# A change to a kernel

A Trainium2 kernel in raw Bass. Each change is traced through the code before it is run; then its result is given, and at the end why.

## The inputs

The reference program's inputs, by name, type and shape:

~~~text
L0_attn_x: float32 [2, 4096, 256]
L0_attn_Wq: float32 [256, 256]
L0_attn_Wk: float32 [256, 256]
L0_attn_Wv: float32 [256, 256]
L0_attn_Walpha: float32 [256, 16]
L0_attn_Wbeta: float32 [256, 16]
L0_attn_A_log: float32 [16]
L0_attn_dt_bias: float32 [16]
L0_attn_Wgate: float32 [256, 256]
L0_attn_Wout: float32 [256, 256]
L0_attn_rms_w: float32 [16]
L0_ffn_gate_w: float32 [32, 256]
L0_ffn_gate_b: float32 [32]
L0_ffn_w1: float32 [32, 257, 1024]
L0_ffn_w2: float32 [32, 1025, 256]
L0_c: float32 [2, 256]
L0_wmod: float32 [256, 1536]
L1_attn_q_w: float32 [256, 256]
L1_attn_q_b: float32 [256]
L1_attn_k_w: float32 [256, 256]
L1_attn_k_b: float32 [256]
L1_attn_v_w: float32 [256, 256]
L1_attn_v_b: float32 [256]
L1_attn_pk_w: float32 [256, 256]
L1_attn_pk_b: float32 [256]
L1_attn_pv_w: float32 [256, 256]
L1_attn_pv_b: float32 [256]
L1_ffn_gate_w: float32 [12, 256]
L1_ffn_expert_bias: float32 [12]
L1_ffn_w1: float32 [8, 512, 256]
L1_ffn_w2: float32 [8, 256, 512]
L1_c: float32 [2, 256]
L1_wmod: float32 [256, 1536]
~~~

## The kernel

This version passes the check below. Parts that the changes do not touch are left out, as marked.

~~~python
import concourse.bass as bass
from concourse import mybir
from concourse.alu_op_type import AluOpType as ALU
from contextlib import ExitStack
F32 = mybir.dt.float32
ACT = mybir.ActivationFunctionType
AX = mybir.AxisListType
AP = bass.AP
BATCH, SEQ, DIM = 2, 4096, 256
TOKENS = BATCH * SEQ
P = 128
HALVES = DIM // P
HEADS, HEAD = 16, 16
CHUNK = 16
GROUPS = TOKENS // (P * CHUNK)
GROUPS_PER_BATCH = GROUPS // BATCH
CHUNKS = TOKENS // CHUNK
MODS = 6 * DIM
MOD_SA, MOD_CA, MOD_GA, MOD_SB, MOD_CB, MOD_GB = range(6)
START = 1
def at(signals):
    return signals + START
class Semaphores:
# ... lines 24 to 29 left out
    def from_zero(self, name):
        self.unstarted.append(self.nc.alloc_semaphore(self.prefix + name))
        return self.unstarted[-1]
# ... lines 33 to 38 left out
            def _(sync):
                for s in self.all:
                    sync.sem_inc(s, START)
class Chain:
    def __init__(self, engine, sem, start=0):
        self.engine, self.sem, self.start, self.steps = engine, sem, start, 0
        self.last = (sem, start)
# ... lines 46 to 49 left out
        self.last = (self.sem, self.start + self.steps)
        return instruction.then_inc(self.sem, 1)
    def tell(self, instruction, sem, value):
        self.last = (sem, value)
# ... lines 54 to 62 left out
def build_modulation(nc, d):
    with ExitStack() as ctx:
        sb = lambda name, shape: ctx.enter_context(nc.sbuf_tensor(name, shape, F32))
        sem = Semaphores(nc, ctx, "")
        c_raw = sb("mod_c", [P, 2, HALVES * BATCH])
        c_silu = sb("mod_c_silu", [P, 2, HALVES * BATCH])
        weights = sb("mod_weights", [P, 2, HALVES, MODS])
# ... lines 70 to 93 left out
            def _(act):
                act.wait_ge(loaded, at(64))
                act.activation(c_silu[:, :, :], c_raw[:, :, :], ACT.Silu).then_inc(silued, 1)
                act.wait_ge(multiplied, at(1))
                for l in range(2):
                    ins = act.copy(rows[:, l, :], out_ps[:, l, 0:MODS])
                    ins.then_inc(copied, 1)
            @block.tensor
            def _(pe):
                pe.wait_ge(silued, at(1))
                for l in range(2):
                    for n in range(MODS // 512):
                        for k in range(HALVES):
                            mm = pe.matmul(out_ps[:, l, n * 512:(n + 1) * 512], c_silu[:, l, k * BATCH:(k + 1) * BATCH],
                                           weights[:, l, k, n * 512:(n + 1) * 512], start=(k == 0), stop=(k == HALVES - 1))
                mm.then_inc(multiplied, 1)
# ... lines 110 to 146 left out
def layernorm_scale(vec, seq, x, moments, scale_shift, tiles, rooted, rooted_value, out=None):
# ... lines 148 to 154 left out
def layernorm_steps(vec, seq, x, stats, moments, scale_shift, tiles, rooted, rooted_value, variances_ready, variances_value, out=None):
    layernorm_moments(vec, seq, x, stats, moments, scale_shift, tiles, variances_ready, variances_value)
    layernorm_scale(vec, seq, x, moments, scale_shift, tiles, rooted, rooted_value, out)
PROJ = 4 * DIM + 2 * HEADS
# ... lines 159 to 168 left out
def build_delta_chunks(nc, d, gamma_last):
# ... lines 170 to 172 left out
    with ExitStack() as ctx:
        sb = lambda name, shape: ctx.enter_context(nc.sbuf_tensor(name, shape, F32))
        ps = lambda name, shape: ctx.enter_context(nc.psum_tensor(name, shape, F32))
        sem = Semaphores(nc, ctx, "dc_")
        weights = sb("dc_weights", [P, HALVES, PROJ])
        ident = sb("dc_ident", [P, P])
# ... lines 179 to 197 left out
        last = sb("dc_last", [P, HEADS, HEAD])
# ... lines 199 to 226 left out
        with nc.Block() as block:
# ... lines 228 to 275 left out
            def _(pe):
                pe.wait_ge(consts, at(80))
                def turn(g, n):
# ... lines 279 to 542 left out
def build_state_scan(nc, d, gamma_last):
    N = TILE_CHUNKS
    with ExitStack() as ctx:
        sb = lambda name, shape: ctx.enter_context(nc.sbuf_tensor("ss_" + name, shape, F32))
        ps = lambda name, shape: ctx.enter_context(nc.psum_tensor("ss_" + name, shape, F32))
        sem = Semaphores(nc, ctx, "ss_")
        both = range(2)
        ident = sb("ident", [P, P])
# ... lines 551 to 587 left out
        with nc.Block() as block:
# ... lines 589 to 622 left out
            def _(pe):
                pe.wait_ge(consts, at(32))
                def turn(tile, i, pair):
# ... lines 626 to 718 left out
def build_delta_outputs(nc, d):
# ... lines 720 to 723 left out
    with ExitStack() as ctx:
        sb = lambda name, shape: ctx.enter_context(nc.sbuf_tensor("do_" + name, shape, F32))
        ps = lambda name, shape: ctx.enter_context(nc.psum_tensor("do_" + name, shape, F32))
        sem = Semaphores(nc, ctx, "do_")
        ident = sb("ident", [P, P])
        w_out = sb("w_out", [P, HALVES, DIM])
        rms_w = sb("rms_w", [P, HEAD])
        both = range(2)
# ... lines 732 to 743 left out
        y_ps = [ps(f"y_ps{i}", [P, 512]) for i in range(2)]
# ... lines 745 to 750 left out
        with nc.Block() as block:
# ... lines 752 to 777 left out
            def _(act):
                with act.Fori(0, GROUPS // 2) as r:
                    for parity in both:
                        g = r * 2 + parity
                        act.wait_ge(rows_in[parity], at((r + 1) * 48))
                        act.activation(gate[parity][:, :, :], gate[parity][:, :, :], ACT.Silu).then_inc(gate_silu, 1)
                        act.wait_ge(rms_ready, at(g + 1))
                        act.activation(rms[:, 1, :], rms[:, 0, :], ACT.Sqrt).then_inc(rms_rooted, 1)
                        for j in range(T):
                            act.wait_ge(turned, at(g * T + j + 1))
                            act.wait_ge(projected, at(g * T + j - 1 if j >= 2 else g * T))
                            act.copy(flat(oT[j % 2][:, :, :]), tr_ps[j % 2][:, 0:2 * P]).then_inc(oT_ready, 1)
            @block.gpsimd
            def _(pool):
                pool.wait_ge(consts, at(48))
                with pool.Fori(0, GROUPS // 2) as r:
                    for parity in both:
                        g = r * 2 + parity
                        pool.wait_ge(gate_silu, at(g + 1))
                        rows = gate[parity][:, :, :].rearrange("p t (h e) -> p (t h) e", e=HEAD)
                        pool.tensor_tensor(rows, rows, rms_w[:, :].unsqueeze(1).broadcast_to([P, T * HEADS, HEAD]), ALU.mult).then_inc(gate_scaled, 1)
# ... lines 799 to 872 left out
EXPERTS, TOP, HIDDEN = 32, 8, 1024
HC = HIDDEN // P
def build_token_choice(nc, d, merged, chosen):
    T = CHUNK
    VEC_STEPS = 41
    with ExitStack() as ctx:
        sb = lambda name, shape: ctx.enter_context(nc.sbuf_tensor("tc_" + name, shape, F32))
        ps = lambda name, shape: ctx.enter_context(nc.psum_tensor("tc_" + name, shape, F32))
        sem = Semaphores(nc, ctx, "tc_")
        ident = sb("ident", [P, P])
# ... lines 883 to 885 left out
        both = range(2)
# ... lines 887 to 900 left out
        consts, order, var_ready, rooted, h_ready, turned, hT_ready = map(sem, (
            "consts", "order", "var_ready", "rooted", "h_ready", "turned", "hT_ready"))
        routed, logits_out, peak_ready, exp_done, chosen_ready, chosen_turned, chosen_copied, summed, merged_out = map(sem, (
# ... lines 904 to 907 left out
        with nc.Block() as block:
            @block.sync
            def _(sync):
                sync.dma_start(ident[:, :], d["ident"]).then_inc(consts, 16)
                sync.dma_start(gate_w[:, :, :], d["gate0_wT"].rearrange("(k p) n -> p k n", p=P)).then_inc(consts, 16)
                sync.dma_start(gate_b[:, :], d["gate0_b"]).then_inc(consts, 16)
                for g in range(GROUPS):
                    i = g % 2
                    if g >= 2:
                        sync.wait_ge(turned, at((g - 1) * T))
                    sync.dma_start(flat(hm[i][:, :, :]), chunk_rows(d["x1"], g)).then_inc(rows_in[i], 16)
                    for n, m in enumerate((MOD_SB, MOD_CB)):
                        sync.dma_start(mod[i][:, n, :], mod_row(d, 0, g, m)).then_inc(rows_in[i], 16)
# ... lines 921 to 963 left out
            def _(act):
                act.wait_ge(consts, at(48))
                with act.Fori(0, GROUPS // 2) as r:
                    for parity in both:
# ... lines 968 to 970 left out
                        for j in range(T):
                            act.wait_ge(turned, at(g * T + j + 1))
                            act.wait_ge(routed, at(g * T + j - 1 if j >= 2 else g * T))
                            act.copy(flat(hT[j % 2][:, :, :]), tr_ps[j % 2][:, 0:2 * P]).then_inc(hT_ready, 1)
# ... lines 975 to 983 left out
                for n in range(GROUPS):
                    act.wait_ge(chosen_turned, at(n + 1))
                    act.copy(chosen_T[:, n * T:(n + 1) * T, :].rearrange("p t e -> p (t e)"), ch_ps[n % 2][:, :]).then_inc(chosen_copied, 1)
                act.wait_ge(summed, at(1))
                for b in range(BATCH):
                    for k in range(HALVES):
                        act.copy(merged[:, k, :, b], mg_ps[:, b, k, :]).then_inc(merged_out, 1)
# ... lines 991 to 1022 left out
def build_experts(nc, d, merged, expert_out):
    DEPTH = 4
    with ExitStack() as ctx:
        sb = lambda name, shape: ctx.enter_context(nc.sbuf_tensor("ex_" + name, shape, F32))
        ps = lambda name, shape: ctx.enter_context(nc.psum_tensor("ex_" + name, shape, F32))
        sem = Semaphores(nc, ctx, "ex_")
        ident = sb("ident", [P, P])
        w1 = [sb(f"w1_{i}", [P, HALVES, HIDDEN]) for i in range(DEPTH)]
        w2 = [sb(f"w2_{i}", [P, HC, DIM]) for i in range(DEPTH)]
# ... lines 1032 to 1036 left out
        rows_ready, rows_turned, picked_ready = map(sem, ("rows_ready", "rows_turned", "picked_ready"))
        passed = sem("passed")
# ... lines 1039 to 1043 left out
        consts, w1_done, h_ready, gelu_ready, w2_done, outs_ready, outs_turned, finished = map(sem, (
# ... lines 1045 to 1047 left out
        ROUNDS = EXPERTS // DEPTH
        sem.start()
        with nc.Block() as block:
            @block.sync
            def _(sync):
                sync.dma_start(ident[:, :], d["ident"]).then_inc(consts, 16)
                sync.dma_start(w1_bias[:, :, :], d["w1_bias"]).then_inc(consts, 16)
                sync.dma_start(w2_bias[:, :], d["w2_all"][:, HIDDEN, :]).then_inc(consts, 16)
                def load_w1(e, i):
                    sync.dma_start(w1[i][:, :, :], d["w1_all"][bass.ds(e, 1), 0:DIM, :].rearrange("a (k p) n -> (a p) k n", p=P)).then_inc(w1_in[i], 16)
                def load_w2(e, i):
                    sync.dma_start(w2[i][:, :, :], d["w2_all"][bass.ds(e, 1), 0:HIDDEN, :].rearrange("a (p c) n -> (a p) c n", p=P)).then_inc(w2_in[i], 16)
# ... lines 1060 to 1072 left out
            def _(pe):
                pe.wait_ge(consts, at(48))
                with pe.Fori(0, ROUNDS) as r:
                    for i in range(DEPTH + 2):
# ... lines 1077 to 1086 left out
                        if 0 < i <= DEPTH:
# ... lines 1088 to 1090 left out
                            pe.sem_inc(passed, 1)
# ... lines 1092 to 1103 left out
            def _(act):
                with act.Fori(0, ROUNDS) as r:
                    for i in range(DEPTH):
                        act.wait_ge(w1_done, at(r * DEPTH + i - 1 if i >= 2 else r * DEPTH))
                        act.copy(picked[:, i % 2, :, :], merged[:, :, bass.ds(r * DEPTH + i, 1), :].rearrange("p k a b -> p k (a b)")).then_inc(picked_ready, 1)
                    for i in range(DEPTH):
                        act.wait_ge(h_ready, at(r * DEPTH + i + 1))
                        act.wait_ge(w2_done, at(r * DEPTH + i - 1 if i >= 2 else r * DEPTH))
                        act.activation(gelu[i % 2][:, :, :], hidden[i % 2][:, :, :], ACT.Gelu).then_inc(gelu_ready, 1)
            @block.vector
            def _(vec):
                vec.wait_ge(consts, at(48))
                with vec.Fori(0, ROUNDS) as r:
                    for i in range(DEPTH + 2):
# ... lines 1118 to 1121 left out
                        if 0 < i <= DEPTH:
# ... lines 1123 to 1125 left out
                            vec.tensor_tensor(hidden[n % 2][:, :, :], h_ps[n % 2][:, :, :],
                                              spread(w1_bias[:, bass.ds(r * DEPTH + n, 1), :].rearrange("p a c -> p (a c)"), BATCH), ALU.add).then_inc(h_ready, 1)
                        if i > 1:
                            n = i - 2
                            vec.wait_ge(w2_done, at(r * DEPTH + n + 1))
                            vec.tensor_copy(outs[:, bass.ds(r * DEPTH + n, 1), :].rearrange("b a f -> b (a f)"), o_ps[n % 2][:, :]).then_inc(outs_ready, 1)
# ... lines 1132 to 1135 left out
def build_scatter(nc, d, chosen, expert_out):
    T = CHUNK
    with ExitStack() as ctx:
        sb = lambda name, shape: ctx.enter_context(nc.sbuf_tensor("sc_" + name, shape, F32))
        ps = lambda name, shape: ctx.enter_context(nc.psum_tensor("sc_" + name, shape, F32))
        sem = Semaphores(nc, ctx, "sc_")
        x = [sb(f"x{i}", [P, T, DIM]) for i in range(2)]
        gb = [sb(f"gb{i}", [P, DIM]) for i in range(2)]
        weights = [sb(f"weights{i}", [EXPERTS, P * T]) for i in range(2)]
        outs = [sb(f"outs{i}", [EXPERTS, DIM]) for i in range(2)]
        gated = [sb(f"gated{i}", [P, 2, DIM]) for i in range(2)]
        y_ps = [ps(f"y_ps{i}", [P, 2, DIM]) for i in range(2)]
        copied, summed, y_used, x_ready = map(sem, ("copied", "summed", "y_used", "x_ready"))
# ... lines 1149 to 1151 left out
        ROUNDS = GROUPS // 2
        sem.start()
        with nc.Block() as block:
            @block.sync
            def _(sync):
                with sync.Fori(0, ROUNDS) as r:
                    for i in range(2):
                        g = r * 2 + i
                        sync.wait_ge(x_out[i], at(r * 16))
                        sync.dma_start(flat(x[i][:, :, :]), chunk_rows(d["x1"], g)).then_inc(rows_in[i], 16)
                        sync.dma_start(gb[i][:, :], mod_row(d, 0, g, MOD_GB)).then_inc(rows_in[i], 16)
                    for i in range(2):
                        g = r * 2 + i
                        sync.wait_ge(x_ready, at((g + 1) * PAIRS_OF_TILES))
                        sync.dma_start(chunk_rows(d["x2"], g), flat(x[i][:, :, :])).then_inc(x_out[i], 16)
                for i in range(2):
                    sync.wait_ge(x_out[i], at(ROUNDS * 16))
            @block.scalar
            def _(act):
                with act.Fori(0, ROUNDS) as r:
                    for i in range(2):
                        g = r * 2 + i
                        act.wait_ge(summed, at(r * 2 * PAIRS_OF_TILES))
                        act.copy(weights[i][:, :], chosen[:, :, :].rearrange("e b s -> e (b s)")[:, bass.ds(g * (P * T), P * T)]).then_inc(copied, 1)
                        act.copy(outs[i][:, :], expert_out[:, bass.ds(r, 1), :].rearrange("e b f -> e (b f)")).then_inc(copied, 1)
            @block.tensor
            def _(pe):
                with pe.Fori(0, ROUNDS) as r:
                    for i in range(2):
                        g = r * 2 + i
                        pe.wait_ge(copied, at((g + 1) * 2))
                        for jj in range(PAIRS_OF_TILES):
                            n = g * PAIRS_OF_TILES + jj
                            pe.wait_ge(y_used, at(n - 1 if jj >= 2 else g * PAIRS_OF_TILES))
                            for s in range(2):
                                j = jj * 2 + s
                                mm = pe.matmul(y_ps[jj % 2][:, s, :], weights[i][:, j:P * T:T], outs[i][:, :], start=True, stop=True)
                            mm.then_inc(summed, 1)
            @block.vector
            def _(vec):
                with vec.Fori(0, ROUNDS) as r:
                    for i in range(2):
                        g = r * 2 + i
                        vec.wait_ge(rows_in[i], at((r + 1) * 32))
                        for jj in range(PAIRS_OF_TILES):
                            n = g * PAIRS_OF_TILES + jj
                            vec.wait_ge(summed, at(n + 1))
                            vec.tensor_tensor(gated[jj % 2][:, :, :], y_ps[jj % 2][:, :, :], gb[i][:, :].unsqueeze(1).broadcast_to([P, 2, DIM]), ALU.mult).then_inc(y_used, 1)
                            vec.wait_ge(y_used, at(n + 1))
                            vec.tensor_tensor(x[i][:, jj * 2:jj * 2 + 2, :], x[i][:, jj * 2:jj * 2 + 2, :], gated[jj % 2][:, :, :], ALU.add).then_inc(x_ready, 1)
# ... lines 1202 to 1206 left out
ALL_STEPS = BATCH * STEPS
NEG = -1e30
TAKEN = -3e38
FFN_EXPERTS, ALL_EXPERTS, DFF = 8, 12, 512
FC = DFF // P
TILES = TOKENS // P
PICKS = 2
SLOT_TILES = PICKS * TILES + FFN_EXPERTS
# ... lines 1215 to 1232 left out
def build_window_attention(nc, d, logits):
# ... lines 1234 to 1237 left out
    with ExitStack() as ctx:
        sb = lambda name, shape, dt=F32: ctx.enter_context(nc.sbuf_tensor("wa_" + name, shape, dt))
        ps = lambda name, shape: ctx.enter_context(nc.psum_tensor("wa_" + name, shape, F32))
        sem = Semaphores(nc, ctx, "wa_")
        ident = sb("ident", [P, P])
# ... lines 1243 to 1251 left out
        both = range(2)
# ... lines 1253 to 1288 left out
        consts, cleared, order, var_ready, rooted, h_ready = map(sem, ("consts", "cleared", "order", "var_ready", "rooted", "h_ready"))
        h_in, x_in, x_out = ([sem(f"{n}{i}") for i in both] for n in ("h_in", "x_in", "x_out"))
        turned, hT_ready, wide_done, wide_out, carried, v_done, v_used, o_done, o_used = map(sem, (
            "turned", "hT_ready", "wide_done", "wide_out", "carried", "v_done", "v_used", "o_done", "o_used"))
        products_ready, scored, sc_used, rest_ready, exp_done, near_done, probs_ready, probs_turned, probs_T_ready, x_ready = map(sem, (
            "products_ready", "scored", "sc_used", "rest_ready", "exp_done", "near_done", "probs_ready", "probs_turned", "probs_T_ready", "x_ready"))
        passed = sem("passed")
        CONSTS = 16 * 15
        CLEARED = 8
        var3_ready, rooted3, h3_ready, h3_out, h3_turned, h3T_ready, routed, logits_used, zeros_ready, zeroed = map(sem, (
            "var3_ready", "rooted3", "h3_ready", "h3_out", "h3_turned", "h3T_ready", "routed", "logits_used", "zeros_ready", "zeroed"))
        sem.start()
        with nc.Block() as block:
            @block.sync
            def _(sync):
                for tile, name in ((ident, "ident"), (ones, "ones"), (means, "means"), (nears, "nears"), (col_bias, "col_bias"),
                                   (band, "band"), (keep, "keep")):
# ... lines 1306 to 1344 left out
            def _(pe):
                pe.wait_ge(consts, at(CONSTS))
                pe.wait_ge(cleared, at(CLEARED))
                def turn(it, i):
# ... lines 1349 to 1446 left out
            def _(act):
# ... lines 1448 to 1455 left out
                def copy_h3(it):
                    for n in range(NT // 2):
                        act.wait_ge(h3_turned, at(it * (NT // 2) + n + 1))
                        act.copy(h3T[:, :, n * 2 * P:(n + 1) * 2 * P], tr_ps[:, :].rearrange("p (k t) -> p k t", k=HALVES)).then_inc(h3T_ready, 1)
                def copy_turned(it):
                    for n in range(NT // 2):
                        act.wait_ge(turned, at(it * (NT // 2) + n + 1))
                        act.copy(hT[:, :, n * 2 * P:(n + 1) * 2 * P], tr_ps[:, :].rearrange("p (k t) -> p k t", k=HALVES)).then_inc(hT_ready, 1)
                def carry(it, i):
                    act.copy(phT[:, :, 0:1], phT[:, :, STEP:STEP + 1]).then_inc(carried, 1)
                    act.copy(kT[i][:, :, 0:WINDOW], kT[1 - i][:, :, STEP:STEP + WINDOW]).then_inc(carried, 1)
# ... lines 1467 to 1482 left out
                def step(it, i, r, front, norm):
# ... lines 1484 to 1490 left out
                    for j in range(NT):
                        act.wait_ge(probs_turned, at(it * NT + j + 1))
                        act.copy(probs_T[j % 2][:, :, :].rearrange("p c q -> p (c q)"), pt_ps[:, 0:2 * P]).then_inc(probs_T_ready, 1)
# ... lines 1494 to 1505 left out
                for n in range(SLOT_TILES // ZERO_TILES):
                    rows = d["xs"][n * ZERO_TILES * P:(n + 1) * ZERO_TILES * P, :]
# ... lines 1508 to 1517 left out
                act.wait_ge(zeroed, at(SLOT_TILES // ZERO_TILES * 16))
# ... lines 1519 to 1534 left out
            def _(vec):
# ... lines 1536 to 1539 left out
                vec.sem_inc(cleared, 1)
# ... lines 1541 to 1566 left out
                def take_logits(seq, it):
                    vec.wait_ge(routed, at(it + 1))
                    seq.tell(vec.tensor_tensor(logits[:, bass.ds(it * NT, NT), :], v_ps[1][:, 0:NT * ALL_EXPERTS].rearrange("p (n e) -> p n e", n=NT),
                                               gate_b[:, :].unsqueeze(1).broadcast_to([P, NT, ALL_EXPERTS]), ALU.add), logits_used, it + 1)
                def step(it, n, r, front, norm):
# ... lines 1572 to 1574 left out
                    def choose(j):
                        i = j
                        mask = band[:, bass.ds(it, 1), :].rearrange("p a c -> p (a c)") if j == 0 else band[:, 1, :]
# ... lines 1578 to 1581 left out
                        vec.sem_inc(passed, 1)
                        seq.done(vec.max(top[i][:, 0, :], scores[i][:, :]))
                        seq.wait()
                        vec.sem_inc(passed, 1)
                        seq.done(vec.match_replace(rest[i][:, 0, :], top[i][:, 0, :], scores[i][:, :], TAKEN))
                        seq.wait()
                        vec.sem_inc(passed, 1)
# ... lines 1589 to 1593 left out
                        vec.sem_inc(passed, 1)
                        seq.tell(vec.match_replace(rest[i][:, 1, :], top[i][:, 1, :], rest[i][:, 0, :], TAKEN), rest_ready, it * NT + j + 1)
                    def weigh(j):
# ... lines 1597 to 1605 left out
                        if j == 0:
                            seq.wait()
                            seq.done(vec.tensor_tensor(one[j][:, INV:INV + 1], one[j][:, INV:INV + 1], keep[:, bass.ds(it, 1)], ALU.mult))
# ... lines 1609 to 1649 left out
                last = ALL_STEPS - 1
                seq = Chain(vec, order, ALL_STEPS * VEC_STEPS - SCALE_STEPS)
                vec.wait_ge(var3_ready, at(ALL_STEPS))
                normalize_x(seq, last, 1)
                take_logits(seq, last)
                vec.wait_ge(logits_used, at(ALL_STEPS))
def slot_rows(dram, tile):
    return dram.rearrange("(n p) f -> n p f", p=P)[bass.ds(tile, 1)].rearrange("a p f -> (a p) f")
def build_slots(nc, d, route):
    E = FFN_EXPERTS
    logits, shares, pass_w, slots, tile_expert = (route[n] for n in ("logits", "shares", "pass_w", "slots", "tile_expert"))
    with ExitStack() as ctx:
        sb = lambda name, shape, dt=F32: ctx.enter_context(nc.sbuf_tensor("sl_" + name, shape, dt))
        ps = lambda name, shape: ctx.enter_context(nc.psum_tensor("sl_" + name, shape, F32))
        sem = Semaphores(nc, ctx, "sl_")
        before = sb("before", [P, P])
        ones = sb("ones", [P, P])
        tile_starts = sb("tile_starts", [P, TILES])
        slot_tiles = sb("slot_tiles", [P, SLOT_TILES])
# ... lines 1669 to 1685 left out
        passed_ends = sb("passed_ends", [P, SLOT_TILES, E - 1])
        expert_f = sb("expert_f", [P, SLOT_TILES])
        rank_ps = ps("rank_ps", [P, TILES, E])
        total_ps = ps("total_ps", [P, TILES, E])
        consts, order, either_ready, counted, gap_ready, gap_exp, found = map(sem, (
            "consts", "order", "either_ready", "counted", "gap_ready", "gap_exp", "found"))
        sem.start()
        with nc.Block() as block:
            @block.sync
            def _(sync):
                sync.dma_start(before[:, :], d["before"]).then_inc(consts, 16)
                sync.dma_start(ones[:, :], d["ones_square"]).then_inc(consts, 16)
                sync.dma_start(tile_starts[:, :], d["tile_starts"]).then_inc(consts, 16)
                sync.dma_start(slot_tiles[:, :], d["slot_tiles"]).then_inc(consts, 16)
                sync.dma_start(numbers[:, :], d["numbers"]).then_inc(consts, 16)
            @block.scalar
            def _(act):
                act.wait_ge(gap_ready, at(1))
                act.activation(gap[:, 1, :], gap[:, 0, :], ACT.Exp).then_inc(gap_exp, 1)
            @block.tensor
            def _(pe):
                pe.wait_ge(consts, at(80))
                pe.wait_ge(either_ready, at(1))
                pe.matmul(rank_ps[:, :, :], before[:, :], either[:, :, :], start=True, stop=True)
                pe.matmul(total_ps[:, :, :], ones[:, :], either[:, :, :], start=True, stop=True).then_inc(counted, 1)
            @block.vector
            def _(vec):
# ... lines 1713 to 1789 left out
                seq.done(vec.tensor_tensor(passed_ends[:, :, :], spread(slot_tiles[:, :], E - 1), ends[:, 0:E - 1].unsqueeze(1).broadcast_to([P, SLOT_TILES, E - 1]), ALU.is_ge))
# ... lines 1791 to 1793 left out
                seq.done(vec.tensor_copy(tile_expert[:, :], expert_f[0:1, :]))
                seq.wait()
def build_dispatch(nc, d, route):
    slots = route["slots"]
    with ExitStack() as ctx:
        sb = lambda name, shape, dt=F32: ctx.enter_context(nc.sbuf_tensor("dp_" + name, shape, dt))
        sem = Semaphores(nc, ctx, "dp_")
        h = [sb(f"h{i}", [P, NT, DIM]) for i in range(2)]
        to = [[sb(f"to{i}_{n}", [P, 1], INT) for n in range(NT * PICKS)] for i in range(2)]
        h_in = [sem(f"h_in{i}") for i in range(2)]
# ... lines 1804 to 1810 stand in the diff
            @block.sync
            def _(sync):
                with sync.Fori(0, ROUNDS) as r:
                    for i in range(2):
                        sync.wait_ge(gone[i], at(r))
                        sync.dma_start(h[i][:, :, :], step_rows(d["h3"], r * 2 + i)).then_inc(h_in[i], 16)
# ... lines 1817 to 1824 stand in the diff
                with vec.Fori(0, ROUNDS) as r:
                    for i in range(2):
                        vec.wait_ge(gone[i], at(r))
                        for k in range(PICKS):
                            for j in range(NT):
                                vec.tensor_copy(to[i][k * NT + j][:, :], slots[:, k, bass.ds((r * 2 + i) * NT + j, 1)]).then_inc(to_ready, 1)
            @block.gpsimd
            def _(pool):
                with pool.Fori(0, ROUNDS) as r:
                    for i in range(2):
                        pool.wait_ge(h_in[i], at((r + 1) * 16))
                        pool.wait_ge(to_ready, at((r * 2 + i + 1) * (NT * PICKS)))
                        pool.sem_inc(passed, 1)
                        for k in range(PICKS):
                            for j in range(NT):
                                pool.indirect_dma_start(d["xs"], bass.IndirectOffsetOnAxis(ap=to[i][k * NT + j][:, :], axis=0), h[i][:, j, :], None,
                                                        bounds_check=SLOTS - 1, oob_is_err=False).then_inc(sent[i], 16)
                    for i in range(2):
                        pool.wait_ge(sent[i], (r + 1) * (NT * PICKS * 16))
# ... lines 1844 to 1969 stand in the diff
    with ExitStack() as ctx:
        sb = lambda name, shape, dt=F32: ctx.enter_context(nc.sbuf_tensor("cb_" + name, shape, dt))
        sem = Semaphores(nc, ctx, "cb_")
        both = range(2)
        gb = [sb(f"gb{i}", [P, DIM]) for i in both]
        x = [sb(f"x{i}", [P, NT, DIM]) for i in both]
        h = [sb(f"h{i}", [P, NT, DIM]) for i in both]
        y = [sb(f"y{i}", [P, PICKS * NT, DIM]) for i in both]
        share = [sb(f"share{i}", [P, PICKS + 1, NT]) for i in both]
        to = [[sb(f"to{i}_{n}", [P, 1], INT) for n in range(NT * PICKS)] for i in both]
        cleared, order, to_ready, passed = map(sem, ("cleared", "order", "to_ready", "passed"))
        rows_in = [sem(f"rows_in{i}") for i in both]
        fetched = [sem.from_zero(f"fetched{i}") for i in both]
        x_ready = [sem(f"x_ready{i}") for i in both]
        x_out = [sem(f"x_out{i}") for i in both]
        ROUNDS = ALL_STEPS // 2
        sem.start()
        with nc.Block() as block:
            @block.sync
            def _(sync):
                with sync.Fori(0, ROUNDS) as r:
                    for i in both:
                        sync.wait_ge(x_out[i], at(r * 16))
                        sync.dma_start(x[i][:, :, :], step_rows(d["x3"], r * 2 + i)).then_inc(rows_in[i], 16)
                        sync.dma_start(h[i][:, :, :], step_rows(d["h3"], r * 2 + i)).then_inc(rows_in[i], 16)
                        sync.dma_start(gb[i][:, :], step_mod(d, r * 2 + i, MOD_GB)).then_inc(rows_in[i], 16)
                    for i in both:
                        sync.wait_ge(x_ready[i], at(r + 1))
                        sync.dma_start(step_rows(d["out"], r * 2 + i), x[i][:, :, :]).then_inc(x_out[i], 16)
                for i in both:
                    sync.wait_ge(x_out[i], at(ROUNDS * 16))
            @block.gpsimd
            def _(pool):
                pool.wait_ge(cleared, at(2))
                with pool.Fori(0, ROUNDS) as r:
                    for i in both:
                        pool.wait_ge(to_ready, at((r * 2 + i + 1) * (NT * PICKS)))
                        pool.sem_inc(passed, 1)
                        for k in range(PICKS):
                            for j in range(NT):
                                pool.indirect_dma_start(y[i][:, k * NT + j, :], None, d["ys"], bass.IndirectOffsetOnAxis(ap=to[i][k * NT + j][:, :], axis=0),
                                                        bounds_check=SLOTS - 1, oob_is_err=False).then_inc(fetched[i], 16)
            @block.vector
            def _(vec):
                for i in both:
                    vec.memset(y[i][:, :, :], 0.0).then_inc(cleared, 1)
                def prepare(seq, step, i, done):
                    vec.wait_ge(x_ready[i], at(done))
                    tiles = bass.ds(step * NT, NT)
                    for k in range(PICKS):
                        for j in range(NT):
                            vec.tensor_copy(to[i][k * NT + j][:, :], slots[:, k, bass.ds(step * NT + j, 1)]).then_inc(to_ready, 1)
# ... lines 2022 to 2041 left out
                with vec.Fori(0, ROUNDS - 1) as r:
                    seq = Chain(vec, order, r * VEC_STEPS + 2 * PREPARE_STEPS)
                    for i in both:
                        combine(seq, r, i)
                        prepare(seq, r * 2 + 2 + i, i, r + 1)
                    assert seq.steps == VEC_STEPS, seq.steps
                seq = Chain(vec, order, (ROUNDS - 1) * VEC_STEPS + 2 * PREPARE_STEPS)
                for i in both:
                    combine(seq, ROUNDS - 1, i)
def build_mixture(nc, d, logits):
    with ExitStack() as ctx:
        sb = lambda name, shape, dt=F32: ctx.enter_context(nc.sbuf_tensor("mx_" + name, shape, dt))
# ... lines 2054 to 2060 stand in the diff
        build_slot_experts(nc, d, route)
        build_combine(nc, d, route)
def build_program(nc, d):
    build_modulation(nc, d)
    with nc.sbuf_tensor("gamma_last", [P, HALVES, CHUNKS], F32) as gamma_last:
        build_delta_chunks(nc, d, gamma_last)
        build_state_scan(nc, d, gamma_last)
    build_delta_outputs(nc, d)
# ... lines 2069 to 2075 left out
    with nc.sbuf_tensor("logits", [P, TILES, ALL_EXPERTS], F32) as logits:
        build_window_attention(nc, d, logits)
        build_mixture(nc, d, logits)
def constants():
# ... lines 2080 to 2088 left out
    tables = {
        "ident": np.eye(P),
# ... lines 2091 to 2101 left out
        "slot_tiles": np.tile(np.arange(SLOT_TILES), (P, 1)),
# ... lines 2103 to 2105 left out
def kernel(**inputs):
# ... lines 2107 to 2112 left out
    layouts = {
# ... lines 2114 to 2126 left out
        "ffn1_w1T": a["L1_ffn_w1"].transpose(0, 2, 1), "ffn1_w2T": a["L1_ffn_w2"].transpose(0, 2, 1),
# ... lines 2128 to 2135 left out
    scratch = {
# ... lines 2137 to 2139 left out
        "xs": (SLOTS, DIM), "ys": (SLOTS, DIM),
# ... lines 2141 to 2147 left out
~~~

## The check

Each version is built for the chip and then run in the instruction-level simulator with its race detector on. The run must end, and the outputs must be finite and agree with the reference within bounds. A version can fail by a data race, a semaphore race, a deadlock, NaN or inf, wrong values, a read of memory that it has not written, or a refusal by the build. The simulator fills memory that was never written with NaN and refuses most reads of bytes that still belong to an earlier tile.

## Change 1, to the kernel above

~~~diff
--- before.py
+++ after.py
@@ -1804,7 +1804,7 @@
         sent = [sem.from_zero(f"sent{i}") for i in range(2)]
         gone = [sem(f"gone{i}") for i in range(2)]
         to_ready, passed, weights_in = sem("to_ready"), sem("passed"), sem("weights_in")
-        w1, w2 = route["w1"], route["w2"]
+        weights, W1 = route["weights"], HALVES * DFF
         ROUNDS = ALL_STEPS // 2
         sem.start()
         with nc.Block() as block:
@@ -1817,8 +1817,8 @@
             @block.scalar
             def _(act):
                 for e in range(FFN_EXPERTS):
-                    act.dma_start(w1[:, e, :].rearrange("p (k f) -> p k f", k=HALVES), d["ffn1_w1T"][e].rearrange("(k p) f -> p k f", p=P)).then_inc(weights_in, 16)
-                    act.dma_start(w2[:, e, :].rearrange("p (c f) -> p c f", c=FC), d["ffn1_w2T"][e].rearrange("(c p) f -> p c f", p=P)).then_inc(weights_in, 16)
+                    act.dma_start(weights[:, e, 0:W1].rearrange("p (k f) -> p k f", k=HALVES), d["ffn1_w1T"][e].rearrange("(k p) f -> p k f", p=P)).then_inc(weights_in, 16)
+                    act.dma_start(weights[:, e, W1:].rearrange("p (c f) -> p c f", c=FC), d["ffn1_w2T"][e].rearrange("(c p) f -> p c f", p=P)).then_inc(weights_in, 16)
                 act.wait_ge(weights_in, at(16 * 2 * FFN_EXPERTS))
             @block.vector
             def _(vec):
@@ -1844,126 +1844,130 @@
                         pool.sem_inc(gone[i], 1)
 def build_slot_experts(nc, d, route):
     tile_expert = route["tile_expert"]
-    N = 2
+    AHEAD = 2
     with ExitStack() as ctx:
         sb = lambda name, shape, dt=F32: ctx.enter_context(nc.sbuf_tensor("se_" + name, shape, dt))
         ps = lambda name, shape: ctx.enter_context(nc.psum_tensor("se_" + name, shape, F32))
         sem = Semaphores(nc, ctx, "se_")
+        both = range(2)
         ident = sb("ident", [P, P])
-        w1, w2 = route["w1"], route["w2"]
-        xs = [[sb(f"xs{i}_{n}", [P, DIM]) for n in range(N)] for i in range(2)]
-        xT = [sb(f"xT{n}", [P, HALVES, P]) for n in range(N)]
-        act1 = [sb(f"act1_{n}", [P, DFF]) for n in range(N)]
-        aT = [sb(f"aT{n}", [P, FC, P]) for n in range(N)]
-        y = [[sb(f"y{i}_{n}", [P, DIM]) for n in range(N)] for i in range(2)]
-        xt_ps = [ps(f"xt_ps{n}", [P, HALVES * P]) for n in range(N)]
-        up_ps = [ps(f"up_ps{n}", [P, DFF]) for n in range(N)]
-        at_ps = [ps(f"at_ps{n}", [P, FC * P]) for n in range(N)]
-        y_ps = [ps(f"y_ps{n}", [P, DIM]) for n in range(N)]
+        weights = route["weights"]
+        xs = [sb(f"xs{i}", [P, DIM]) for i in range(2 * AHEAD)]
+        w = [sb(f"w{i}", [P, 2 * HALVES * DFF]) for i in both]
+        xT = [sb(f"xT{i}", [P, HALVES, P]) for i in both]
+        aT = [sb(f"aT{i}", [P, FC, P]) for i in both]
+        y = [sb(f"y{i}", [P, DIM]) for i in both]
+        xt_ps = [ps(f"xt_ps{i}", [P, 512]) for i in both]
+        up_ps = [ps(f"up_ps{i}", [P, FC * P]) for i in both]
+        y_ps = [ps(f"y_ps{i}", [P, 512]) for i in both]
         consts = sem("consts")
-        xs_in = [sem(f"xs_in{i}") for i in range(2)]
-        y_out = [sem.from_zero(f"y_out{i}") for i in range(2)]
-        y_gone = [sem(f"y_gone{i}") for i in range(2)]
-        x_turned, xT_ready, up_done, act_ready, a_turned, aT_ready, down_done, y_ready = map(sem, (
-            "x_turned", "xT_ready", "up_done", "act_ready", "a_turned", "aT_ready", "down_done", "y_ready"))
-        both = range(2)
-        ROUNDS = SLOT_TILES // (2 * N)
+        xs_in = [sem(f"xs_in{i}") for i in range(2 * AHEAD)]
+        y_out = [sem(f"y_out{i}") for i in both]
+        x_turned, xT_ready, w_ready, up_done, act_ready, down_done, y_ready, passed = map(sem, (
+            "x_turned", "xT_ready", "w_ready", "up_done", "act_ready", "down_done", "y_ready", "passed"))
+        ROUNDS = SLOT_TILES // (2 * AHEAD)
         sem.start()
         with nc.Block() as block:
             @block.sync
             def _(sync):
                 sync.dma_start(ident[:, :], d["ident"]).then_inc(consts, 16)
-                with sync.Fori(0, ROUNDS) as r:
-                    for i in range(2):
-                        for n in range(N):
-                            sync.wait_ge(x_turned, at((r * 2 + i) * N - N + n + 1 if i > 0 else r * (2 * N)))
-                            sync.dma_start(xs[i][n][:, :], slot_rows(d["xs"], (r * 2 + i) * N + n)).then_inc(xs_in[i], 16)
+                for i in range(2 * AHEAD):
+                    sync.dma_start(xs[i][:, :], slot_rows(d["xs"], i)).then_inc(xs_in[i], 16)
+                def round_of(r, more):
+                    for i in range(2 * AHEAD):
+                        tile = r * (2 * AHEAD) + i
+                        if more:
+                            sync.wait_ge(x_turned, at(tile + 1))
+                            sync.dma_start(xs[i][:, :], slot_rows(d["xs"], tile + 2 * AHEAD)).then_inc(xs_in[i], 16)
+                        sync.wait_ge(y_ready, at(tile + 1))
+                        sync.dma_start(slot_rows(d["ys"], tile), y[i % 2][:, :]).then_inc(y_out[i % 2], 16)
+                with sync.Fori(0, ROUNDS - 1) as r:
+                    round_of(r, True)
+                round_of(ROUNDS - 1, False)
+                for i in both:
+                    sync.wait_ge(y_out[i], at(16 * SLOT_TILES // 2))
             @block.tensor
             def _(pe):
                 pe.wait_ge(consts, at(16))
-                def experts_of(turn):
-                    return [pe.value_load(tile_expert[0:1, bass.ds(turn + n, 1)], min_val=0, max_val=FFN_EXPERTS - 1) for n in range(N)]
-                def turn_rows(turn, i, used):
-                    pe.wait_ge(xs_in[i], at(used * (16 * N)))
-                    for n in range(N):
-                        pe.wait_ge(xT_ready, at(turn))
+                def turn_rows(tile, i, r):
+                    pe.wait_ge(xs_in[i % (2 * AHEAD)], at((r + 1) * 16))
+                    pe.wait_ge(xT_ready, at(tile - 1 if i >= 2 else tile))
+                    for k in range(HALVES):
+                        mm = pe.transpose(xt_ps[i % 2][:, k * P:(k + 1) * P], xs[i % (2 * AHEAD)][:, k * P:(k + 1) * P], ident[:, :])
+                    mm.then_inc(x_turned, 1)
+                def up(tile, i):
+                    pe.wait_ge(w_ready, at(tile + 1))
+                    pe.wait_ge(xT_ready, at(tile + 1))
+                    pe.wait_ge(act_ready, at(tile - 1 if i >= 2 else tile))
+                    for c in range(FC):
                         for k in range(HALVES):
-                            mm = pe.transpose(xt_ps[n][:, k * P:(k + 1) * P], xs[i][n][:, k * P:(k + 1) * P], ident[:, :])
-                        mm.then_inc(x_turned, 1)
-                def up(turn):
-                    experts = experts_of(turn)
-                    for n in range(N):
-                        pe.wait_ge(xT_ready, at(turn + n + 1))
-                        pe.wait_ge(act_ready, at(turn))
-                        for k in range(HALVES):
-                            mm = pe.matmul(up_ps[n][:, :], xT[n][:, k, :], w1[:, bass.ds(experts[n], 1), k * DFF:(k + 1) * DFF].rearrange("p a f -> p (a f)"),
+                            mm = pe.matmul(up_ps[i % 2][:, c * P:(c + 1) * P], w[i % 2][:, k * DFF + c * P:k * DFF + (c + 1) * P], xT[i % 2][:, k, :],
                                            start=(k == 0), stop=(k == HALVES - 1))
-                        mm.then_inc(up_done, 1)
-                def turn_hidden(turn):
-                    for n in range(N):
-                        pe.wait_ge(act_ready, at(turn + n + 1))
-                        pe.wait_ge(aT_ready, at(turn))
-                        for c in range(FC):
-                            mm = pe.transpose(at_ps[n][:, c * P:(c + 1) * P], act1[n][:, c * P:(c + 1) * P], ident[:, :])
-                        mm.then_inc(a_turned, 1)
-                def down(turn):
-                    experts = experts_of(turn)
-                    for n in range(N):
-                        pe.wait_ge(aT_ready, at(turn + n + 1))
-                        pe.wait_ge(y_ready, at(turn))
-                        for c in range(FC):
-                            mm = pe.matmul(y_ps[n][:, :], aT[n][:, c, :], w2[:, bass.ds(experts[n], 1), c * DIM:(c + 1) * DIM].rearrange("p a f -> p (a f)"),
-                                           start=(c == 0), stop=(c == FC - 1))
-                        mm.then_inc(down_done, 1)
+                    mm.then_inc(up_done, 1)
+                def down(tile, i):
+                    pe.wait_ge(act_ready, at(tile + 1))
+                    pe.wait_ge(y_ready, at(tile - 1 if i >= 2 else tile))
+                    for c in range(FC):
+                        mm = pe.matmul(y_ps[i % 2][:, 0:DIM], aT[i % 2][:, c, :], w[i % 2][:, HALVES * DFF + c * DIM:HALVES * DFF + (c + 1) * DIM],
+                                       start=(c == 0), stop=(c == FC - 1))
+                    mm.then_inc(down_done, 1)
                 def round_of(r, last):
-                    for i in both:
-                        turn, more = (r * 2 + i) * N, not (last and i == 1)
-                        turn_hidden(turn)
-                        if more:
-                            turn_rows(turn + N, 1 - i, r + 1 + i)
-                        down(turn)
-                        if more:
-                            up(turn + N)
-                turn_rows(0, 0, 1)
-                up(0)
+                    for i in range(2 * AHEAD):
+                        tile = r * (2 * AHEAD) + i
+                        if not last or i + 2 < 2 * AHEAD:
+                            turn_rows(tile + 2, i + 2, r + (i + 2) // (2 * AHEAD))
+                        if not last or i + 1 < 2 * AHEAD:
+                            up(tile + 1, i + 1)
+                        down(tile, i)
+                turn_rows(0, 0, 0)
+                turn_rows(1, 1, 0)
+                up(0, 0)
                 with pe.Fori(0, ROUNDS - 1) as r:
-                    round_of(r, last=False)
-                round_of(ROUNDS - 1, last=True)
+                    round_of(r, False)
+                round_of(ROUNDS - 1, True)
             @block.scalar
             def _(act):
-                with act.Fori(0, ROUNDS) as r:
-                    for i in both:
-                        turn = (r * 2 + i) * N
-                        for n in range(N):
-                            act.wait_ge(x_turned, at(turn + n + 1))
-                            act.wait_ge(up_done, at(turn))
-                            act.copy(xT[n][:, :, :].rearrange("p k t -> p (k t)"), xt_ps[n][:, :]).then_inc(xT_ready, 1)
-                        for n in range(N):
-                            act.wait_ge(up_done, at(turn + n + 1))
-                            act.wait_ge(a_turned, at(turn))
-                            act.activation(act1[n][:, :], up_ps[n][:, :], ACT.Silu).then_inc(act_ready, 1)
+                def copy_xT(tile, i):
+                    act.wait_ge(x_turned, at(tile + 1))
+                    act.wait_ge(up_done, at(tile - 1 if i >= 2 else tile))
+                    act.copy(xT[i % 2][:, :, :].rearrange("p k t -> p (k t)"), xt_ps[i % 2][:, 0:HALVES * P]).then_inc(xT_ready, 1)
+                def silu(tile, i):
+                    act.wait_ge(up_done, at(tile + 1))
+                    act.wait_ge(down_done, at(tile - 1 if i >= 2 else tile))
+                    act.activation(aT[i % 2][:, :, :].rearrange("p c t -> p (c t)"), up_ps[i % 2][:, :], ACT.Silu).then_inc(act_ready, 1)
+                def round_of(r, last):
+                    for i in range(2 * AHEAD):
+                        tile = r * (2 * AHEAD) + i
+                        silu(tile, i)
+                        if not last or i + 2 < 2 * AHEAD:
+                            copy_xT(tile + 2, i + 2)
+                copy_xT(0, 0)
+                copy_xT(1, 1)
+                with act.Fori(0, ROUNDS - 1) as r:
+                    round_of(r, False)
+                round_of(ROUNDS - 1, True)
             @block.vector
             def _(vec):
-                with vec.Fori(0, ROUNDS) as r:
-                    for i in range(2):
-                        turn = (r * 2 + i) * N
-                        for n in range(N):
-                            vec.wait_ge(a_turned, at(turn + n + 1))
-                            vec.wait_ge(down_done, at(turn))
-                            vec.tensor_copy(aT[n][:, :, :].rearrange("p c t -> p (c t)"), at_ps[n][:, :]).then_inc(aT_ready, 1)
-                        for n in range(N):
-                            vec.wait_ge(y_gone[i], at(r))
-                            vec.wait_ge(down_done, at(turn + n + 1))
-                            vec.tensor_copy(y[i][n][:, :], y_ps[n][:, :]).then_inc(y_ready, 1)
-            @block.gpsimd
-            def _(pool):
-                with pool.Fori(0, ROUNDS) as r:
-                    for i in range(2):
-                        for n in range(N):
-                            pool.wait_ge(y_ready, at((r * 2 + i) * N + n + 1))
-                            pool.dma_start(slot_rows(d["ys"], (r * 2 + i) * N + n), y[i][n][:, :]).then_inc(y_out[i], 16)
-                        pool.wait_ge(y_out[i], (r + 1) * (16 * N))
-                        pool.sem_inc(y_gone[i], 1)
+                def take_weights(tile, i):
+                    expert = vec.value_load(tile_expert[0:1, bass.ds(tile, 1)], min_val=0, max_val=FFN_EXPERTS - 1)
+                    vec.wait_ge(down_done, at(tile - 1 if i >= 2 else tile))
+                    vec.sem_inc(passed, 1)
+                    vec.tensor_copy(w[i % 2][:, :], weights[:, bass.ds(expert, 1), :].rearrange("p a f -> p (a f)")).then_inc(w_ready, 1)
+                def take_y(tile, i, r):
+                    vec.wait_ge(down_done, at(tile + 1))
+                    vec.wait_ge(y_out[i % 2], at((r * AHEAD + i // 2) * 16))
+                    vec.tensor_copy(y[i % 2][:, :], y_ps[i % 2][:, 0:DIM]).then_inc(y_ready, 1)
+                def round_of(r, last):
+                    for i in range(2 * AHEAD):
+                        tile = r * (2 * AHEAD) + i
+                        take_y(tile, i, r)
+                        if not last or i + 2 < 2 * AHEAD:
+                            take_weights(tile + 2, i + 2)
+                take_weights(0, 0)
+                take_weights(1, 1)
+                with vec.Fori(0, ROUNDS - 1) as r:
+                    round_of(r, False)
+                round_of(ROUNDS - 1, True)
 def build_combine(nc, d, route):
     slots, shares, pass_w = route["slots"], route["shares"], route["pass_w"]
     VEC_STEPS, PREPARE_STEPS = 30, 2
@@ -2054,7 +2058,7 @@
         route = {
             "logits": logits, "shares": sb("shares", [P, PICKS, TILES]), "pass_w": sb("pass_w", [P, TILES]),
             "slots": sb("slots", [P, PICKS, TILES], INT), "tile_expert": sb("tile_expert", [1, SLOT_TILES], INT),
-            "w1": sb("w1", [P, FFN_EXPERTS, HALVES * DFF]), "w2": sb("w2", [P, FFN_EXPERTS, FC * DIM]),
+            "weights": sb("weights", [P, FFN_EXPERTS, 2 * HALVES * DFF]),
         }
         build_slots(nc, d, route)
         build_dispatch(nc, d, route)
~~~

### Trace

**Step 1. The diff by hunk.**
- Dispatch: `w1, w2` become one `weights`, with `W1 = HALVES * DFF`. The scalar engine's loads now target column ranges 0:W1 and W1: of each expert.
- Slot experts, buffers: `xs` becomes four buffers, `w`, `xT`, `aT` and `y` are pairs, `act1` goes, and PSUM becomes three pairs. `at_ps` goes.
- Semaphores: `w_ready` and `passed` are new; `a_turned`, `aT_ready` and `y_gone` go; `y_out` now starts at `START`.
- Sync: prologue loads, then loads and stores. The Pool block goes.
- PE: `turn_rows`, `up`, `down`, skewed by tile. Scalar: `copy_xT`, `silu`. Vector: `take_weights`, `take_y`.
- Mixture: `route` holds `weights` as [P, 8, 2048].

**Step 2. Shapes and space.** HALVES * DFF = 2 * 512 = 1024 and FC * DIM = 4 * 256 = 1024, so 2 * HALVES * DFF = 2048 holds both parts. The `weights` table is 64 KiB per partition, as the two old tables were together. Local SBUF is 4 + 16 + 2 + 4 + 2 + 0.5 = 28.5 KiB against 18.5 before, small growth. PSUM is six tiles of 2 KiB, or fewer, in eight banks. The weights are loaded with 16 DMAs of 16, matching `at(16 * 2 * FFN_EXPERTS)`. SLOT_TILES = 2 * 64 + 8 = 136, so ROUNDS = 136 // 4 = 34 with no remainder.

**Step 3. Is the transposed product right?** In `up`, the stationary operand is `w[:, k*DFF + c*P ...]`, [dim, 128 hidden], and the moving one is `xT[:, k, :]`, [dim, 128 tokens]. The output is [hidden, tokens], which Silu writes straight into `aT`. In `down`, `aT[:, c, :]` is stationary and the 256-column slice at 1024 + c*256 is moving, giving [tokens, DIM]. The algebra holds without the former hidden transpose.

Four groups share one bank of `up_ps`. Does `start` at c = 1 destroy c = 0? The Trainium skill's PSUM page says that the flag clears bits over the bank and not data; group c = 0 has both its k terms by then, because k is the inner loop. Its columns stay intact.

**Step 4. Sync queue and its semaphores.** `xs[i]` is reloaded after `x_turned >= at(tile + 1)`, and that transpose itself waited for `xs_in[i]` at `(r + 1) * 16`. So one load per semaphore is in flight. `turn_rows(tile + 2, i + 2, r + (i + 2) // 4)` for i = 2 uses `xs[0]` with use r + 1, which is the load issued for tile 4(r + 1). For stores, `take_y` waits for `(r * 2 + i // 2) * 16`: tile 2 waits for 16, tile 4 for 32. Each is the store two tiles back. The end value 16 * 136 // 2 = 1088 is 68 stores per parity. These counts are consistent.

**Step 5. The prologues, with counts of signals after `START`.** `at` adds the one that `sem.start()` gives, so `at(n)` needs n real increments.

PE: `turn_rows(0, 0, 0)` needs the load and `xT_ready` 0; `x_turned` becomes 1. `turn_rows(1, 1, 0)` has i = 1, so it waits for `xT_ready` at tile = 1. Scalar: `copy_xT(0, 0)` needs `x_turned` 1 and `up_done` 0; `xT_ready` becomes 1. PE then transposes tile 1; `x_turned` is 2. `up(0, 0)` needs `w_ready` 1, `xT_ready` 1, `act_ready` 0.

Vector: `take_weights(0, 0)` waits for `down_done` at 0, copies, and `w_ready` becomes 1. So `up(0, 0)` runs and `up_done` is 1. Scalar's `copy_xT(1, 1)` waits for `x_turned` 2 and `up_done` at tile = 1, which is now met; `xT_ready` is 2. `silu(0, 0)` follows and `act_ready` is 1.

**Step 6. Does the Vector prologue pass its second call?** The line is `vec.wait_ge(down_done, at(tile - 1 if i >= 2 else tile))`. For `take_weights(1, 1)`, i = 1 is below 2, so the value is `at(1)`: one real increment of `down_done`. Only `mm.then_inc(down_done, 1)` in `down` supplies it, so the copy of tile 1's weights stands behind `down(0, 0)`.

Where is `down(0, 0)` on PE? In `round_of(r, False)` at r = 0, i = 0 the order is `turn_rows(2, 2, 0)`, then `up(1, 1)`, then `down(0, 0)`. `turn_rows(2, 2, 0)` waits for `xT_ready` at 1 and passes. `up(1, 1)` begins with `pe.wait_ge(w_ready, at(tile + 1))`, tile = 1, so it needs two real increments of `w_ready`. The second comes only from the copy in `take_weights(1, 1)`.

PE therefore waits for Vector's copy, and Vector waits for a PE instruction that stands later in PE's own stream. Each engine's waits hold its stream in program order, so PE cannot reach `down(0, 0)`.

**Step 7. Could something else free it?** `w_ready` has one increment site, in `take_weights`; `down_done` has one, in `down`. `START` is counted in both waits by `at`, so it gives no slack. The `passed` increment meets no wait. Sync stops at `y_ready >= at(1)`, whose source `take_y(0, 0, 0)` is behind Vector's blocked call. Scalar goes on to `copy_xT(2, 2)`, which passes with `up_done` 1, and then stops at `silu(1, 1)`, needing `up_done` 2. No engine has work that raises either count.

**Step 8. Would later trips have the same cycle?** At i = 2, `take_weights(tile + 2, i + 2)` always has index at least 2, so it waits for tile − 1 and would be fine. The cycle comes from the prologue call `take_weights(1, 1)` only, but nothing gets past it.

**Step 9. Remaining places.** `xT` reuse waits for `up_done` two tiles back, `aT` reuse for `down_done` two back, `up_ps` for `act_ready` two back and `y_ps` for `y_ready` two back. `w` is copied SBUF to SBUF on Vector by a register-held expert index, bounded by `min_val` and `max_val`. `tile_expert` is written in `build_slots` before its closing `seq.wait()`. No conflict occurs before the stop in step 6.

**Step 10. Weighing.** No earlier fault is found in shapes, space or the first transposes. The cycle between `take_weights(1, 1)` and `up(1, 1)` is certain on every schedule, since it depends on constants alone. The forecast is that the run stops in the slot-expert block with PE waiting on `w_ready` and Vector on `down_done`.

Verdict before the run: it deadlocks (chance of passing: 3 in 100).

### Result

The version deadlocked.

~~~text
DeadlockException: Deadlock detected!
simulate(): machine quiescent with 5 timeline(s) still parked — deadlock:
  Core 0: PE waits for DVE, DVE waits for PE.
  The program has branches, so an instruction said to be still to come may never run.
  Core 0: PE is stuck at I-14725 (EventSemaphore, just before kernel.py:1904): se_w_ready (Sem109) is 2 and must be >= 3. DVE I-14988 (TensorCopy, kernel.py:1955) would add 1, but comes 2 instructions after I-14987, where DVE is stuck; 6 more instructions would add to it.
  Core 0: DVE is stuck at I-14987 (EventSemaphore, just before kernel.py:1955): se_down_done (Sem112) is 1 and must be >= 2. PE I-14741 (Matmult, kernel.py:1911) would add 1, but comes 13 instructions after I-14725, where PE is stuck; 7 more instructions would add to it.
  Core 0: ACT is stuck at I-14914 (EventSemaphore, just before kernel.py:1937): se_up_done (Sem110) is 2 and must be >= 3. PE I-14733 (Matmult, kernel.py:1904) would add 1, but comes 8 instructions after I-14725, where PE is stuck; 6 more instructions would add to it.
  Core 0: PL is stuck at I-15185 (EventSemaphore, just before kernel.py:34): barrier_Pool_Activation_PE_DVE_SP_gather (Sem96) is 0 and must be >= 4. ACT I-15176 (Drain, just after kernel.py:1937) would add 1, but comes 30 instructions after I-14914, where ACT is stuck; 19 more instructions would add to it.
  ... the rest is left out
~~~

## Trying a fix

Step 6 found it. With START counted, `se_w_ready` at 2 of 3 is `up(1, 1)`, and `se_down_done` at 1 of 2 is `take_weights(1, 1)`. Both prologue copies fill fresh `w` buffers, so they need count 0. The same expression elsewhere is stricter than needed but closes no cycle.

~~~diff
--- before.py
+++ after.py
@@ -1951,5 +1951,5 @@
                 def take_weights(tile, i):
                     expert = vec.value_load(tile_expert[0:1, bass.ds(tile, 1)], min_val=0, max_val=FFN_EXPERTS - 1)
-                    vec.wait_ge(down_done, at(tile - 1 if i >= 2 else tile))
+                    vec.wait_ge(down_done, at(tile - 1 if i >= 2 else 0))
                     vec.sem_inc(passed, 1)
                     vec.tensor_copy(w[i % 2][:, :], weights[:, bass.ds(expert, 1), :].rearrange("p a f -> p (a f)")).then_inc(w_ready, 1)
~~~

Only the two prologue calls have `i` below 2, so both now pass on `START` alone and `w_ready` gains its second signal before `up(1, 1)` needs it. Later calls still wait for the `down` two tiles back, which guards reuse of `w`. No buffer or count changes. The remaining risk is a fault past the first tile, previously hidden; the later waits, recounted, show no cycle and no uncovered reuse. Chance of passing: 90 in 100.

The patched version passed the check.

The pass confirms that the wait in `take_weights` was the block, and runs the buffer reuse beyond tile 0 in the simulator; the patched version was not run on a chip. It cures the fault, keeps the whole change and gives up no protection.

## Why change 1 failed

Each engine meets its waits in its own stream's order, so two waits whose suppliers lie behind each other never end; the code and the message give this rule. Before the change no such pair existed: PE read the weight tables directly, with no copy to wait for.

A chip would hang too: the waits are real semaphore waits, and the Trainium skill's page on debugging hangs names an unsatisfiable set of semaphore waits as a usual cause.

The trace in hindsight. Step 6 decided it, and step 7 showed that neither count has another source; ACT parked where step 7 put it, at `silu(1, 1)`. The counts recompute: 34 rounds, 1088 for `y_out`, 28.5 against 18.5 KiB. Step 9 is inexact: it puts the reuse waits of `aT`, `up_ps` and `y_ps` two tiles back, but where the index is below 2 the lines of `silu`, `up` and `down` take `else tile`, in every round, and so wait for the tile just before. That is stricter, so it loses no protection, and the forecast does not rest on it. The first result could not test the buffer reuse of step 9 beyond the stop; the patched version, whose wait for `w` keeps the two-tile spacing from tile 2 on, ran clean in the simulator.

To carry over. When a pipeline is skewed so that one engine prepares tile 1 before another finishes tile 0, evaluate each buffer-reuse wait for every call, the prologue calls included, and look where its supplier stands in the other engine's stream: a fallback such as `else tile` can demand a count that the consumer supplies only after it has waited for the prepared tile.
